# A change to a kernel

A Trainium2 kernel in raw Bass. Each change is traced through the code before it is run; then its result is given, and at the end why.

## The inputs

From the reference program:

~~~python
kernel_name = 'mk_decoder_preln_d1_seqx_r2_2d5325'
~~~

The reference program's inputs, by name, type and shape:

~~~text
x: float32 [4, 2048, 512]
ctx_1024: float32 [4, 128, 512]
mask_BxS2_bf1: bool [4, 128]
L0_attn_qkv_w: float32 [1536, 512]
L0_attn_qkv_b: float32 [1536]
L0_attn_out_w: float32 [512, 512]
L0_attn_out_b: float32 [512]
L0_xattn_Wq: float32 [512, 512]
L0_xattn_bq: float32 [512]
L0_xattn_Wk: float32 [512, 512]
L0_xattn_bk: float32 [512]
L0_xattn_Wv: float32 [512, 512]
L0_xattn_bv: float32 [512]
L0_xattn_Wo: float32 [512, 512]
L0_xattn_bo: float32 [512]
L0_ffn_Win: float32 [512, 64]
L0_ffn_bin_: float32 [64]
L0_ffn_W1: float32 [64, 16]
L0_ffn_b1: float32 [64, 16]
L0_ffn_W2: float32 [64, 16]
L0_ffn_b2: float32 [64]
L0_ffn_Wout: float32 [64, 512]
L0_ffn_bout: float32 [512]
~~~

## The kernel

This version passes the check below. Parts that the changes do not touch are left out, as marked.

~~~python
from contextlib import ExitStack
import numpy as np
import concourse.bass as bass
from concourse import mybir
F32 = mybir.dt.float32
F32R = mybir.dt.float32r
F16 = mybir.dt.float16
U8 = mybir.dt.uint8
ALU = mybir.AluOpType
ACT = mybir.ActivationFunctionType
AX = mybir.AxisListType
P = 128
D = 512
DK = D // P
R = 4
S = 2048
H = 16
DH = D // H
C = 128
TILES = S // P
SCALE = DH ** -0.5
EPS = 1e-5
# ... lines 23 to 30 left out
def wait(eng, sem, count):
    if isinstance(count, int) and count <= 0:
        return
    eng.wait_ge(sem, count)
def wait_each(eng, *pairs):
    pairs = [(sem, count if isinstance(count, int) else eng.snap(count)) for sem, count in pairs]
    for sem, count in pairs:
        wait(eng, sem, count)
def bcast(ap, n):
    return ap.rearrange("p (a b) -> p a b", b=1).to_broadcast([ap.shape[0], ap.shape[1], n])
def run_steps(eng, step, last):
    for j in (-1, 0, 1, 2):
        step(j, j % 2)
    with eng.Fori(0, (TILES - 4) // 2) as i:
        step(2 * i + 3, 1)
# ... lines 46 to 56 stand in the diff
            return stack.enter_context(nc.sbuf_tensor(name, shape, dt))
        def sem(name):
            return stack.enter_context(nc.semaphore(name))
        ctx = sb("ctx", [P, R, D])
        raw = [sb(f"raw{i}", [P, DK, D]) for i in range(STAGES)]
        wkv = [[sb(f"wkv{i}_{h}", [P, DK, D], F32R) for h in range(2)] for i in range(2)]
# ... lines 63 to 68 left out
        mask = sb("mask", [P, R * C])
        bkv = sb("bkv", [P, 2, DK])
# ... lines 71 to 76 stand in the diff
        in_raw = [sem(f"in_raw{i}") for i in range(STAGES)]
        zeroed, ident_ready = sem("zeroed"), sem("ident_ready")
        w_hi, w_lo = sem("w_hi"), sem("w_lo")
        trans, t_hi, t_lo = sem("trans"), sem("t_hi"), sem("t_lo")
        kvt_done, kvt_sb = sem("kvt_done"), sem("kvt_sb")
        k_masked, k_hi, k_lo = sem("k_masked"), sem("k_hi"), sem("k_lo")
        bk_scaled, mask_f, mask_inv, fill_ready, mask_rows = (
# ... lines 84 to 98 stand in the diff
            sp.dma_start(ctx[:, :, :], ctx_in.rearrange("b c d -> c b d")).then_inc(in_ctx, 16)
            for n, (src, _, _) in enumerate(pieces):
                wait(sp, w_lo, n - STAGES + 1)
                sp.dma_start(raw[n % STAGES][:, :, :],
# ... lines 103 to 116 left out
            sp.wait_ge(kv_out, 16 * (2 * R + 2))
        @block.gpsimd
        def _(pool):
            nc.gpsimd.memset(ident[:, :], 0.0).then_inc(zeroed, 1)
# ... lines 121 to 126 stand in the diff
            pe.wait_ge(in_ctx, 16)
            for k in range(DK):
# ... lines 129 to 138 stand in the diff
                        for a, b in PASSES:
                            last = nc.tensor.matmul(ps[m][:, :], wkv[i][a][:, k, m * P:(m + 1) * P],
                                                    ctxT[b][:, k, :], start=(n == 0), stop=(n == 11))
                            n += 1
# ... lines 143 to 148 stand in the diff
                        last.then_inc(v_trans, 1)
        @block.scalar
        def _(act):
            act.dma_start(mask8[:, :], mask_in.rearrange("b c -> (b c)").rearrange("(o n) -> o n", o=1).to_broadcast([P, R * C])
# ... lines 153 to 177 stand in the diff
                nc.scalar.activation(kvT[:, m, :], ps[m][:, :], ACT.Identity, bias=bkv[:, 1, m:m + 1]
                                     ).then_inc(kvt_sb, 1)
            for r in range(R):
                act.wait_ge(v_trans, r + 1)
                nc.scalar.activation(vparts[:, r, 0, :], pv[r][:, :], ACT.Copy).then_inc(v_h, 1)
        @block.vector
        def _(dve):
            def split_lo(n):
                dve.wait_ge(w_hi, n + 1)
                nc.vector.tensor_tensor(pieces[n][2], raw[n % STAGES][:, :, :], pieces[n][1].bitcast(F32),
                                        ALU.subtract).then_inc(w_lo, 1)
# ... lines 189 to 197 left out
            for k in range(DK):
                dve.wait_ge(t_hi, k + 1)
                nc.vector.tensor_tensor(ctxT[1][:, k, :], ps[k][:, :], ctxT[0][:, k, :].bitcast(F32),
                                        ALU.subtract).then_inc(t_lo, 1)
            dve.wait_ge(in_mask, 16)
# ... lines 203 to 212 stand in the diff
                nc.vector.tensor_copy(khi[:, m, :], kvT[:, m, :]).then_inc(k_hi, 1)
                dve.wait_ge(k_hi, m + 1)
                nc.vector.tensor_tensor(klo[:, m, :], kvT[:, m, :], khi[:, m, :].bitcast(F32),
                                        ALU.subtract).then_inc(k_lo, 1)
            nc.vector.tensor_scalar(mask[:, :], mask[:, :], -1.0, 1.0, ALU.mult, ALU.add).then_inc(mask_inv, 1)
# ... lines 218 to 228 stand in the diff
                dve.wait_ge(v_max, 2 * m + 1)
                nc.vector.tensor_scalar(vscale[:, m:m + 1], vscale[:, m:m + 1], 1e-30, None, ALU.max).then_inc(v_max, 1)
                dve.wait_ge(v_max, 2 * m + 2)
# ... lines 232 to 237 stand in the diff
                                        ALU.subtract).then_inc(v_l, 1)
def self_block(nc, x_in, x1_dram, w_in, keep):
    with ExitStack() as stack:
        def sb(name, shape, dt=F32):
# ... lines 242 to 253 stand in the diff
        prod_pool = sb("prod_pool", [P, 2, D])
        attn = sb("attn", [P, R, D])
        aT = [[sb(f"aT{b}_{h}", [P, DK, P], F32R) for h in range(2)] for b in range(2)]
        logit = sb("logit", [P, R, R, H])
        prob = sb("prob", [P, R, R, H])
        top = sb("top", [P, R, H])
        total = sb("total", [P, R, H])
        stats = sb("stats", [P, R, 6])
        mv = sb("mv", [P, R, 2])
        vare = sb("vare", [P, R])
        rstd = sb("rstd", [P, R])
        nmr = sb("nmr", [P, R])
        half = sb("half", [P, R])
        tb = [stack.enter_context(nc.psum_tensor(f"tb{i}", [P, 512], F32)) for i in range(2)]
        qb = [stack.enter_context(nc.psum_tensor(f"qb{i}", [P, 512], F32)) for i in range(4)]
        ob = [stack.enter_context(nc.psum_tensor(f"ob{i}", [P, 512], F32)) for i in range(2)]
        x_in_sem = [keep["x_in"], sem("x_in1")]
        x1_out = [sem(f"x1_out{p}") for p in range(2)]
        consts, fill_set = sem("consts"), sem("fill_set")
# ... lines 273 to 280 stand in the diff
        pv_mul, pv_half, attn_dve = sem("pv_mul"), sem("pv_half"), sem("attn_dve")
# ... lines 282 to 288 stand in the diff
        stage_win, stage_wf = xn[:, :, 0:2 * M], xn[:, :, 2 * M:2 * M + P]
        pieces = [([(qk[:, 0, :, :], w_in["wq"].rearrange(blocks, p=P))], keep["wq"], qk[:, 0, :, :]),
                  ([(qk[:, 1, :, :], w_in["wo"].rearrange(blocks, p=P))], keep["wo"], qk[:, 1, :, :]),
                  ([(stage_win[:, :, M * z:M * z + M], w_in["win"].rearrange(blocks, p=P)) for z in range(2)],
# ... lines 293 to 295 left out
        def wait_x(eng, j, p, shift):
            q = (p + shift) % 2
            count = 16 * ((j + shift) // 2 + 1) if isinstance(j, int) else 8 * (j + shift - q) + 16
            eng.wait_ge(x_in_sem[q], count)
        block = stack.enter_context(nc.Block())
        @block.sync
        def _(sp):
# ... lines 303 to 313 stand in the diff
                    for n, (loads, _, _) in enumerate(pieces):
                        for dst, part in loads:
                            sp.dma_start(dst, part).then_inc(in_w[n], 16)
# ... lines 317 to 319 left out
                    sp.dma_start(x[0][:, :, :],
                                 x1_dram[0, 0:R * P, :].rearrange("(t p) d -> p t d", p=P)).then_inc(keep["x1_in"], 16)
                if has(j, -1):
                    at = rows(j - 1)
# ... lines 324 to 330 stand in the diff
        def _(pool):
# ... lines 332 to 338 stand in the diff
                    nc.gpsimd.tensor_tensor(
# ... lines 340 to 344 left out
                    dst = attn[:, t, :] if s == 0 else prod_pool[:, 0, :]
                    nc.gpsimd.tensor_tensor(dst, prod_pool[:, 0, :], prod_pool[:, 1, :],
                                            ALU.add).then_inc(pool_step, 1)
                pool.wait_ge(pool_step, base + 4)
                nc.gpsimd.tensor_tensor(attn[:, t, :], attn[:, t, :], prod_pool[:, 0, :],
# ... lines 350 to 371 stand in the diff
                    else:
                        wait(pool, x1_out[p], 8 * (j - p))
                    wait_x(pool, j, p, 0)
# ... lines 375 to 397 stand in the diff
                if not has(j):
                    return
# ... lines 400 to 408 stand in the diff
                        last = nc.tensor.matmul(qb[g % 4][:, :], xT[p][a][:, k, t * P:(t + 1) * P],
                                                wqkv[b][:, k, c * D:(c + 1) * D],
                                                start=(n == 0), stop=(n == 11))
                        n += 1
                last.then_inc(qkv_psum, 1)
            def transpose_row(bank, src, t):
                for k in range(DK):
                    last = nc.tensor.transpose(tb[bank][:, k * P:(k + 1) * P], src[:, t, k * P:(k + 1) * P],
# ... lines 417 to 422 stand in the diff
                    a = j - 1
                    if t < 2:
# ... lines 425 to 470 stand in the diff
                    return
                a_ = j - 1
                wait(pe, at_lo, R * a_ + t + 1)
                wait(pe, x1_done, R * a_ + t - 1)
                n = 0
                for k in range(DK):
                    for a, b in PASSES:
                        last = nc.tensor.matmul(ob[t % 2][:, :], aT[t % 2][a][:, k, :],
# ... lines 479 to 485 stand in the diff
                def a_hi(t):
                    if not has(j, -1):
                        return
                    a = j - 1
# ... lines 490 to 496 stand in the diff
                    tok = slice(t * P, (t + 1) * P)
# ... lines 498 to 516 stand in the diff
                    loads, (whi, _), staging = pieces[n]
                    act.wait_ge(in_w[n], 16 * len(loads))
                    act.wait_ge(qkv_psum, N_QKV * TILES)
                    for k in range(DK):
                        if n == 1:
                            last = nc.scalar.activation(whi[:, k, :], staging[:, k, :], ACT.Copy,
                                                        scale=keep["vscale"][:, k:k + 1])
# ... lines 524 to 532 stand in the diff
                    wait_x(act, j, p, 1)
                    wait(act, xt_psum, R * (j + 1))
# ... lines 535 to 588 stand in the diff
                    wait(dve, qk_sum, R * (j + 1))
                    nc.vector.tensor_reduce(top[:, :, :], logit[:, :, :, :].rearrange("p t s h -> p t h s"),
# ... lines 591 to 600 stand in the diff
                    wait(dve, exp_done, a + 1)
                    nc.vector.tensor_reduce(total[:, :, :], prob[:, :, :, :].rearrange("p t s h -> p t h s"),
                                            AX.X, ALU.add).then_inc(tot_done, 1)
# ... lines 604 to 618 stand in the diff
                                            bcast(prob[:, t, :, :].rearrange("p s h -> p (s h)"), DH),
                                            ALU.mult).then_inc(pv_mul, 1)
                def weigh_sum(t):
# ... lines 622 to 628 left out
                    nc.vector.tensor_tensor(attn[:, t, :], prod[:, 0, :], prod[:, 1, :],
                                            ALU.add).then_inc(attn_dve, 1)
                def a_lo(t):
                    if not has(j, -1):
# ... lines 633 to 641 stand in the diff
                    wait(dve, out_psum, R * a + t + 1)
                    wait(dve, res_done, a + 1)
                    nc.vector.tensor_tensor(xres[1 - p][:, t, :], ob[t % 2][:, :], xres[1 - p][:, t, :],
                                            ALU.add).then_inc(x1_done, 1)
                def split_lo(n):
                    if not is_step(j, TILES):
                        return
                    _, (whi, wlo), staging = pieces[n]
                    dve.wait_ge(w_hi, n + 1)
                    for k in range(DK):
                        if n == 1:
                            last = nc.vector.scalar_tensor_tensor(out=wlo[:, k, :], in0=staging[:, k, :],
                                                                  scalar=keep["vscale"][:, k:k + 1],
                                                                  in1=whi[:, k, :].bitcast(F32),
                                                                  op0=ALU.mult, op1=ALU.subtract)
# ... lines 657 to 713 stand in the diff
        turns += [("xT", 2 * t - 2), ("xT", 2 * t - 1)]
# ... lines 715 to 721 left out
TURNS = [turn for t in range(R) for turn in slot_turns(t)]
# ... lines 723 to 735 left out
    shift = {"pv": -(i == 0), "aT": -(i == 0), "wo": -(i < 2), "x2T": -(i < 3), "pT": 0,
             "xT": 1, "q": 1, "s": -1, "out": -2}[kind]
# ... lines 738 to 745 left out
    at = TURNS.index(turn) - 4
    while True:
        step, place = (j, at) if at >= 0 else (j - 1, at + len(TURNS))
        if isinstance(step, int) and step < -1:
            return None
        kind, i = TURNS[place]
# ... lines 752 to 756 left out
def cross_block(nc, x1_dram, scratch, w_in, b_in, out, keep):
    with ExitStack() as stack:
        def sb(name, shape, dt=F32):
            return stack.enter_context(nc.sbuf_tensor(name, shape, dt))
        def sem(name):
            return stack.enter_context(nc.semaphore(name))
        ident, vscale = keep["ident"], keep["vscale"]
# ... lines 764 to 770 left out
        ones = sb("ones", [P, P], F32R)
# ... lines 772 to 777 left out
        xn = sb("xn_c", [P, 2, D])
        xT = [sb(f"xT_c{h}", [P, DK, 4 * P], F32R) for h in range(2)]
        q = [sb(f"q{h}", [P, DK, 4 * P], F32R) for h in range(2)]
        prob = sb("prob_c", [P, H, C])
        pT = [sb(f"pT{h}", [C, H, P], F16) for h in range(2)]
        attn = sb("attn_c", [P, D])
# ... lines 784 to 791 left out
        total = sb("total_c", [P, 2, H])
        rtotal = sb("rtotal", [P, H])
        half = sb("half_c", [P, R])
        stats, mv, vare, rstd = (sb(f"{n}_c", sh) for n, sh in
                                 (("stats", [P, R, 6]), ("mv", [P, R, 2]), ("vare", [P, R]), ("rstd", [P, R])))
# ... lines 797 to 802 left out
        hi = {k: sem(f"hi_{k}") for k in ("xT", "x2T", "aT", "pT", "q")}
# ... lines 804 to 807 left out
        bn_done, mv_done, var_done, rstd_done, xm_done, xn_done, res_done = (
            sem(f"c_{n}") for n in ("bn", "mv", "var", "rstd", "xm", "xn", "res"))
# ... lines 810 to 843 left out
            def step(j, p):
                if has(j, 1) and not is_step(j, -1):
                    at = tokens((j + 1) * (R * P), R * P)
                    wait_each(sp, (xn_done, R * (j + 1)), (res_done, R * (j + 1)))
                    sp.dma_start(x1[:, :, :], x1_flat[at, :].rearrange("(t p) d -> p t d", p=P)).then_inc(x1_in, 16)
                if active(j - 1, "out", 3):
                    store(j - 1, 1 - p, 3)
                for t in range(R - 1):
                    if active(j, "out", t):
                        store(j, p, t)
                if has(j, 1):
                    load_ctx(j + 1, 1 - p)
# ... lines 856 to 974 left out
                            transpose_tile(bank(j, p, ("xT", i)), xn[:, i % 2, :]).then_inc(psum["xT"], 1)
# ... lines 976 to 1197 left out
def build_program(nc, x, ctx, mask, w, b, out, debug_x1=None):
# ... lines 1199 to 1202 left out
    with ExitStack() as stack:
        def sb(name, shape, dt=F32):
            return stack.enter_context(nc.sbuf_tensor(name, shape, dt))
        keep = {"ident": sb("ident", [P, P]), "vscale": sb("vscale", [P, DK])}
        keep["x_tile"] = sb("x_tile0", [P, R, D])
        keep["x_in"] = stack.enter_context(nc.semaphore("x_in0"))
        keep["x1_in"] = stack.enter_context(nc.semaphore("x1_in"))
        keep["wqkv"] = [sb(f"wqkv{h}", [P, DK, 3 * D], F32R) for h in range(2)]
        for name, first, width in (("wq", 0, D), ("wo", D, D), ("win", 2 * D, 2 * M), ("wf", 2 * D + 2 * M, P)):
            keep[name] = [part[:, :, first:first + width] for part in keep["wqkv"]]
        with ExitStack() as stack1:
# ... lines 1214 to 1220 stand in the diff
        if debug_x1 is None:
            cross_block(nc, x1_dram, scratch, w, b, out, keep)
# ... lines 1223 to 1246 left out
    ctx = dram("in_ctx", given["ctx_1024"])
# ... lines 1248 to 1251 left out
~~~

## The check

Each version is built for the chip and then run in the instruction-level simulator with its race detector on. The run must end, and the outputs must be finite and agree with the reference within bounds. A version can fail by a data race, a semaphore race, a deadlock, NaN or inf, wrong values, a read of memory that it has not written, or a refusal by the build. The simulator fills memory that was never written with NaN and refuses most reads of bytes that still belong to an earlier tile.

## Change 1, to the kernel above

~~~diff
--- before.py
+++ after.py
@@ -46,11 +46,20 @@
         step(2 * i + 4, 0)
     for j in range(TILES - 1, last + 1):
         step(j, j % 2)
+def run_self_steps(eng, step):
+    for j in (-1, 0, 1, 2):
+        step(j, j % 2)
+    with eng.Fori(0, (TILES - 6) // 2) as i:
+        step(2 * i + 3, 1)
+        step(2 * i + 4, 0)
+    for j in range(TILES - 3, TILES + 1):
+        step(j, j % 2)
 def is_step(j, n):
     return isinstance(j, int) and j == n
 def has(j, shift=0):
     return not isinstance(j, int) or 0 <= j + shift < TILES
 STAGES = 4
+TB_TURNS = [("x", 0), ("x", 1), ("x", 2), ("x", 3), ("a", 0), ("a", 1), ("a", 2), ("a", 3)]
 def prepare_block(nc, x_in, ctx_in, mask_in, w_in, b_in, scratch, keep):
     with ExitStack() as stack:
         def sb(name, shape, dt=F32):
@@ -71,6 +80,9 @@
         rvs = sb("rvs", [P, DK])
         fill = sb("fill", [P, 1])
         maskfill = sb("maskfill", [P, R * C], F32R)
+        ones = sb("ones_w", [P, P])
+        part = ctx[:, 0:2, :]
+        shift = sb("shift", [P, 3, D])
         ps = [stack.enter_context(nc.psum_tensor(f"pp{i}", [P, 512], F32)) for i in range(4)]
         pv = [stack.enter_context(nc.psum_tensor(f"pvt{i}", [P, 512], F32)) for i in range(R)]
         in_ctx, in_mask, in_bkv, in_bias = sem("in_ctx"), sem("in_mask"), sem("in_bkv"), sem("in_bias")
@@ -84,15 +96,21 @@
             sem("bk_scaled"), sem("mask_f"), sem("mask_inv"), sem("fill_ready"), sem("mask_rows"))
         v_max, v_rcp, v_unit = sem("v_max"), sem("v_rcp"), sem("v_unit")
         v_trans, v_h, v_l = sem("v_trans"), sem("v_h"), sem("v_l")
-        kv_out, bias_ready = sem("kv_out"), sem("bias_ready")
+        kv_out = sem("kv_out")
+        part_sum, col_in, col_sum, shift_ready, w_fixed = (
+            sem("part_sum"), sem("col_in"), sem("col_sum"), sem("shift_ready"), sem("w_fixed"))
+        b_scaled, ones_ready = sem("b_scaled"), sem("ones_ready")
         ident, wqkv, wout = keep["ident"], keep["wqkv"], keep["wout"]
-        bqkv, bout, vscale = keep["bqkv"], keep["bout"], keep["vscale"]
+        bout, vscale = keep["bout"], keep["vscale"]
         k_dram, v_dram = scratch["k"], scratch["v"]
-        pieces = ([(w_in["wk"], wkv[0][0][:, :, :], wkv[0][1][:, :, :]),
-                   (w_in["wv"], wkv[1][0][:, :, :], wkv[1][1][:, :, :])]
-                  + [(w_in["wqkv"][:, c * D:(c + 1) * D], wqkv[0][:, :, c * D:(c + 1) * D],
-                      wqkv[1][:, :, c * D:(c + 1) * D]) for c in range(3)]
-                  + [(w_in["wout"], wout[0][:, :, :], wout[1][:, :, :])])
+        def chunk(c):
+            cols = slice(c * D, (c + 1) * D)
+            return w_in["wqkv"][:, cols], wqkv[0][:, :, cols], wqkv[1][:, :, cols]
+        pieces = [(w_in["wk"], wkv[0][0][:, :, :], wkv[0][1][:, :, :]), chunk(0), chunk(1),
+                  (w_in["wv"], wkv[1][0][:, :, :], wkv[1][1][:, :, :]), chunk(2),
+                  (w_in["wout"], wout[0][:, :, :], wout[1][:, :, :])]
+        KV_PIECE = (0, 3)
+        QKV_PIECE = (1, 2, 4)
         block = stack.enter_context(nc.Block())
         @block.sync
         def _(sp):
@@ -121,6 +139,27 @@
             pool.wait_ge(zeroed, 1)
             nc.gpsimd.affine_select(out=ident[:, :], in_=ident[:, :], compare_op=ALU.not_equal, fill=1.0,
                                     base=0, pattern=[[-1, P]], channel_multiplier=1).then_inc(ident_ready, 1)
+            nc.gpsimd.memset(ones[:, :], 1.0).then_inc(ones_ready, 1)
+            def column_part(c):
+                n = QKV_PIECE[c]
+                pool.wait_ge(in_raw[n % STAGES], 16 * (n // STAGES + 1))
+                wait(pool, col_sum, c)
+                pool.wait_ge(trans, DK)
+                nc.gpsimd.tensor_tensor(part, raw[n % STAGES][:, 0:2, :], raw[n % STAGES][:, 2:4, :],
+                                        ALU.add).then_inc(part_sum, 1)
+                pool.wait_ge(part_sum, c + 1)
+                nc.gpsimd.tensor_tensor(ctx[:, 0, :], ctx[:, 0, :], ctx[:, 1, :], ALU.add).then_inc(col_in, 1)
+            def shift_weights(c):
+                n = QKV_PIECE[c]
+                pool.wait_ge(shift_ready, c + 1)
+                nc.gpsimd.tensor_tensor(raw[n % STAGES][:, :, :], raw[n % STAGES][:, :, :],
+                                        shift[:, c:c + 1, :].to_broadcast([P, DK, D]), ALU.add).then_inc(w_fixed, 1)
+            column_part(0)
+            column_part(1)
+            shift_weights(0)
+            shift_weights(1)
+            column_part(2)
+            shift_weights(2)
         @block.tensor
         def _(pe):
             pe.wait_ge(ident_ready, 1)
@@ -129,10 +168,19 @@
                 for r in range(R):
                     last = nc.tensor.transpose(ps[k][:, r * C:(r + 1) * C], ctx[:, r, k * P:(k + 1) * P], ident[:, :])
                 last.then_inc(trans, 1)
+            def column_sum(c):
+                pe.wait_ge(ones_ready, 1)
+                pe.wait_ge(col_in, c + 1)
+                nc.tensor.matmul(pv[c][:, :], ones[:, :], ctx[:, 0, :], start=True, stop=True).then_inc(col_sum, 1)
+            column_sum(0)
             pe.wait_ge(t_lo, DK)
             for i in range(2):
-                pe.wait_ge(w_lo, i + 1)
+                pe.wait_ge(w_lo, KV_PIECE[i] + 1)
                 for m in range(DK):
+                    if i == 0 and m == 2:
+                        column_sum(1)
+                    if i == 1 and m == 2:
+                        column_sum(2)
                     wait(pe, kvt_sb, DK * (i - 1) + m + 1)
                     n = 0
                     for k in range(DK):
@@ -143,6 +191,7 @@
                     last.then_inc(kvt_done, 1)
             for m in range(DK):
                 pe.wait_ge(v_unit, m + 1)
+                pe.wait_ge(shift_ready, 3)
                 for r in range(R):
                     last = nc.tensor.transpose(pv[r][:, m * P:(m + 1) * P], kvT[:, m, r * C:(r + 1) * C], ident[:, :])
                     if m == DK - 1:
@@ -153,25 +202,27 @@
                           ).then_inc(in_mask, 16)
             for i, name in enumerate(("bk", "bv")):
                 act.dma_start(bkv[:, i, :], b_in[name]).then_inc(in_bkv, 16)
-            act.dma_start(bqkv[:, :], b_in["bqkv"].rearrange("(o n) -> o n", o=1).to_broadcast([P, 3 * D])
-                          ).then_inc(in_bias, 16)
+            act.dma_start(shift[:, :, :].rearrange("p c n -> p (c n)"),
+                          b_in["bqkv"].rearrange("(o n) -> o n", o=1).to_broadcast([P, 3 * D])).then_inc(in_bias, 16)
             act.dma_start(bout[:, :], b_in["bout"].rearrange("(o n) -> o n", o=1).to_broadcast([P, D])
                           ).then_inc(in_bias, 16)
             def split_hi(n):
                 act.wait_ge(in_raw[n % STAGES], 16 * (n // STAGES + 1))
+                if n in QKV_PIECE:
+                    act.wait_ge(w_fixed, QKV_PIECE.index(n) + 1)
                 nc.scalar.activation(pieces[n][1], raw[n % STAGES][:, :, :], ACT.Copy).then_inc(w_hi, 1)
             for k in range(DK):
                 act.wait_ge(trans, k + 1)
                 nc.scalar.activation(ctxT[0][:, k, :], ps[k][:, :], ACT.Copy).then_inc(t_hi, 1)
-            for n in range(4):
+            for n in range(2):
                 split_hi(n)
             act.wait_ge(bk_scaled, 1)
             for m in range(DK):
                 act.wait_ge(kvt_done, m + 1)
                 nc.scalar.activation(kvT[:, m, :], ps[m][:, :], ACT.Identity, bias=bkv[:, 0, m:m + 1],
                                      scale=SCALE).then_inc(kvt_sb, 1)
-                if m + 4 < len(pieces):
-                    split_hi(m + 4)
+                if m + 2 < len(pieces):
+                    split_hi(m + 2)
             for m in range(DK):
                 act.wait_ge(kvt_done, DK + m + 1)
                 act.wait_ge(k_lo, m + 1)
@@ -203,10 +254,20 @@
             nc.vector.tensor_copy(mask[:, :], mask8[:, :]).then_inc(mask_f, 1)
             dve.wait_ge(in_bkv, 32)
             nc.vector.tensor_scalar(bkv[:, 0, :], bkv[:, 0, :], SCALE, None, ALU.mult).then_inc(bk_scaled, 1)
-            for n in range(4):
-                split_lo(n)
+            dve.wait_ge(in_bias, 32)
+            nc.vector.tensor_scalar(shift[:, :, :], shift[:, :, :], 1.0 / D, None, ALU.mult).then_inc(b_scaled, 1)
+            def column_shift(c):
+                dve.wait_ge(b_scaled, 1)
+                dve.wait_ge(col_sum, c + 1)
+                nc.vector.scalar_tensor_tensor(out=shift[:, c, :], in0=pv[c][:, :], scalar=-1.0 / D, in1=shift[:, c, :],
+                                               op0=ALU.mult, op1=ALU.add).then_inc(shift_ready, 1)
+            split_lo(0)
+            column_shift(0)
             dve.wait_ge(mask_f, 1)
             for m in range(DK):
+                if m == 2:
+                    column_shift(1)
+                    split_lo(1)
                 dve.wait_ge(kvt_sb, m + 1)
                 nc.vector.tensor_tensor(kvT[:, m, :], kvT[:, m, :], mask[:, :], ALU.mult).then_inc(k_masked, 1)
                 dve.wait_ge(k_masked, m + 1)
@@ -218,11 +279,11 @@
             dve.wait_ge(mask_inv, 1)
             dve.wait_ge(fill_ready, 3)
             nc.vector.tensor_scalar(maskfill[:, :], mask[:, :], fill[:, 0:1], None, ALU.mult).then_inc(mask_rows, 1)
-            dve.wait_ge(in_bias, 32)
-            nc.vector.tensor_scalar(bqkv[:, 0:D], bqkv[:, 0:D], SCALE, None, ALU.mult).then_inc(bias_ready, 1)
+            split_lo(2)
+            split_lo(3)
             for m in range(DK):
-                if m + 4 < len(pieces):
-                    split_lo(m + 4)
+                if m == 2:
+                    column_shift(2)
                 dve.wait_ge(kvt_sb, DK + m + 1)
                 nc.vector.tensor_reduce(vscale[:, m:m + 1], kvT[:, m, :], AX.X, ALU.max,
                                         apply_absolute_value=True).then_inc(v_max, 1)
@@ -232,6 +293,8 @@
                 nc.vector.reciprocal(rvs[:, m:m + 1], vscale[:, m:m + 1]).then_inc(v_rcp, 1)
                 dve.wait_ge(v_rcp, m + 1)
                 nc.vector.tensor_scalar(kvT[:, m, :], kvT[:, m, :], rvs[:, m:m + 1], None, ALU.mult).then_inc(v_unit, 1)
+            split_lo(4)
+            split_lo(5)
             for r in range(R):
                 dve.wait_ge(v_h, r + 1)
                 nc.vector.tensor_tensor(vparts[:, r, 1, :], pv[r][:, :], vparts[:, r, 0, :],
@@ -242,12 +305,11 @@
             return stack.enter_context(nc.sbuf_tensor(name, shape, dt))
         def sem(name):
             return stack.enter_context(nc.semaphore(name))
-        ident, wqkv, wout, bqkv, bout = keep["ident"], keep["wqkv"], keep["wout"], keep["bqkv"], keep["bout"]
+        ident, wqkv, wout, bout = keep["ident"], keep["wqkv"], keep["wout"], keep["bout"]
         x = [keep["x_tile"], sb("x_tile1", [P, R, D])]
         xres = [sb(f"xres{p}", [P, R, D]) for p in range(2)]
         xn = sb("xn", [P, R, D])
         xT = [[sb(f"xT{p}_{h}", [P, DK, R * P], F32R) for h in range(2)] for p in range(2)]
-        xT_raw = sb("xT_raw", [P, 2, DK, P])
         qk = sb("qk", [P, 2, R, D])
         v = sb("v", [P, R, D])
         prod = sb("prod", [P, R, D])
@@ -273,8 +335,8 @@
         bn_done, mv_done, var_done, rstd_done, nmr_done, xn_done = (
             sem("bn_done"), sem("mv_done"), sem("var_done"), sem("rstd_done"), sem("nmr_done"), sem("xn_done"))
         res_done = sem("res_done")
-        xt_psum, xt_hi, xt_raw, xt_lo = sem("xt_psum"), sem("xt_hi"), sem("xt_raw"), sem("xt_lo")
-        qkv_psum, qk_sb, v_raw, v_sb = sem("qkv_psum"), sem("qk_sb"), sem("v_raw"), sem("v_sb")
+        xt_psum, xt_hi, xt_lo = sem("xt_psum"), sem("xt_hi"), sem("xt_lo")
+        qkv_psum, qkv_sb, nmr_raw = sem("qkv_psum"), sem("qkv_sb"), sem("nmr_raw")
         qk_mul, qk_sum, top_done, sub_done, exp_done, tot_done, rcp_done, prob_done = (
             sem("qk_mul"), sem("qk_sum"), sem("top_done"), sem("sub_done"), sem("exp_done"), sem("tot_done"),
             sem("rcp_done"), sem("prob_done"))
@@ -282,7 +344,7 @@
         pool_step, attn_pool = sem("pool_step"), sem("attn_pool")
         at_psum, at_hi, at_lo = sem("at_psum"), sem("at_hi"), sem("at_lo")
         out_psum, x1_done = sem("out_psum"), sem("x1_done")
-        N_QK, N_QKV = 2 * R, 3 * R
+        N_QKV = 3 * R
         in_w = [sem(f"in_w{i}") for i in range(4)]
         w_hi, w_lo = sem("cw_hi"), sem("cw_lo")
         blocks = "(k p) n -> p k n"
@@ -303,11 +365,11 @@
             def rows(j):
                 return bass.ds(j * P, P) if isinstance(j, int) else bass.ds(sp.snap(j * P), P)
             def step(j, p):
-                if has(j, 1) and not is_step(j, -1):
-                    at = rows(j + 1)
-                    wait_each(sp, (xn_done, R * j), (res_done, j))
-                    sp.dma_start(x[1 - p][:, :, :],
-                                 x_in[:, at, :].rearrange("t p d -> p t d")).then_inc(x_in_sem[1 - p], 16)
+                if has(j, 2):
+                    at = rows(j + 2)
+                    wait_each(sp, (xn_done, R * (j + 1)), (res_done, j + 1))
+                    sp.dma_start(x[p][:, :, :],
+                                 x_in[:, at, :].rearrange("t p d -> p t d")).then_inc(x_in_sem[p], 16)
                 if is_step(j, TILES):
                     sp.wait_ge(qk_sum, R * TILES)
                     sp.wait_ge(xt_psum, R * TILES)
@@ -324,7 +386,7 @@
                     wait(sp, x1_done, R * j)
                     sp.dma_start(x1_dram[:, at, :].rearrange("t p d -> p t d"),
                                  xres[1 - p][:, :, :]).then_inc(x1_out[1 - p], 16)
-            run_steps(sp, step, TILES)
+            run_self_steps(sp, step)
             for p in range(2):
                 sp.wait_ge(x1_out[p], 16 * (TILES // 2))
         @block.gpsimd
@@ -332,7 +394,7 @@
             def weigh(a, t):
                 base = 8 * a + 4 * (t - 2)
                 wait(pool, prob_done, a + 1)
-                wait(pool, v_sb, R * (a + 1))
+                wait(pool, qkv_sb, N_QKV * (a + 1))
                 wait(pool, at_psum, R * (a - 1) + t + 1)
                 for s in (0, 2):
                     wait(pool, pool_step, base + s)
@@ -350,22 +412,13 @@
                                         ALU.add).then_inc(attn_pool, 1)
                 pool.wait_ge(attn_pool, 2 * a + t - 1)
             def step(j, p):
-                def x_lo(t):
-                    if not has(j, 1):
-                        return
-                    tok = slice(t * P, (t + 1) * P)
-                    wait(pool, xt_raw, R * (j + 1) + t + 1)
-                    nc.gpsimd.tensor_tensor(xT[1 - p][1][:, :, tok], xT_raw[:, t % 2, :, :],
-                                            xT[1 - p][0][:, :, tok].bitcast(F32),
-                                            ALU.subtract).then_inc(xt_lo, 1)
-                def v_bias(t):
-                    if not has(j):
-                        return
-                    wait(pool, v_raw, R * j + t + 1)
-                    nc.gpsimd.tensor_tensor(v[:, t, :], v[:, t, :], bqkv[:, 2 * D:3 * D],
-                                            ALU.add).then_inc(v_sb, 1)
+                if has(j, 1):
+                    wait(pool, var_done, j + 2)
+                    wait(pool, xn_done, R * (j + 1))
+                    nc.gpsimd.tensor_tensor(rstd[:, :], vare[:, :], half[:, :], ALU.pow).then_inc(rstd_done, 1)
                 if has(j, -1):
                     weigh(j - 1, 2)
+                    weigh(j - 1, 3)
                 if has(j):
                     if isinstance(j, int):
                         wait(pool, x1_out[p], 16 * (j // 2))
@@ -375,23 +428,9 @@
                     for t in range(R):
                         last = nc.gpsimd.tensor_tensor(xres[p][:, t, :], x[p][:, t, :], bout[:, :], ALU.add)
                     last.then_inc(res_done, 1)
-                if has(j, -1):
-                    weigh(j - 1, 3)
-                if has(j, 1):
-                    wait(pool, var_done, j + 2)
-                    wait(pool, xn_done, R * (j + 1))
-                    nc.gpsimd.tensor_tensor(rstd[:, :], vare[:, :], half[:, :], ALU.pow).then_inc(rstd_done, 1)
-                x_lo(0)
-                v_bias(0)
-                v_bias(1)
-                x_lo(1)
-                v_bias(2)
-                x_lo(2)
-                x_lo(3)
-                v_bias(3)
             nc.gpsimd.memset(half[:, :], -0.5).then_inc(consts, 1)
             pool.wait_ge(consts, 1)
-            run_steps(pool, step, TILES)
+            run_self_steps(pool, step)
         @block.tensor
         def _(pe):
             def products(j, p, g):
@@ -400,9 +439,7 @@
                 c, t = g // R, g % R
                 if c == 0:
                     wait(pe, xt_lo, R * j + t + 1)
-                    wait(pe, v_raw, R * j + t - 3)
-                else:
-                    wait(pe, qk_sb, N_QK * j + g - 3)
+                wait(pe, qkv_sb, N_QKV * j + g - 3)
                 n = 0
                 for k in range(DK):
                     for a, b in PASSES:
@@ -417,6 +454,13 @@
                                                ident[:, :])
                 return last
             def step(j, p):
+                def turn_free(n):
+                    kind, t = TB_TURNS[n - 2] if n >= 2 else TB_TURNS[n + 6]
+                    at = j if n >= 2 else j - 1
+                    if kind == "a":
+                        wait(pe, at_lo, R * (at - 1) + t + 1) if has(at, -1) else None
+                    else:
+                        wait(pe, xt_lo, R * (at + 1) + t + 1) if has(at, 1) and not is_step(at, -2) else None
                 def attn_T(t):
                     if not has(j, -1):
                         return
@@ -425,46 +469,32 @@
                         wait(pe, attn_dve, 2 * a + t + 1)
                     else:
                         wait(pe, attn_pool, 2 * a + t - 1)
-                    if t < 2 and has(j):
-                        wait(pe, xt_raw, R * j + t + 3)
-                    elif t < 2:
-                        wait(pe, at_lo, R * (a - 1) + t + 3)
-                    elif t == 2:
-                        wait(pe, at_lo, R * a + 1)
-                    elif has(j, 1):
-                        wait(pe, xt_raw, R * (j + 1) + 1)
-                    else:
-                        wait(pe, at_lo, R * a + 2)
-                    transpose_row((0, 1, 0, 1)[t], attn, t).then_inc(at_psum, 1)
+                    n = TB_TURNS.index(("a", t))
+                    turn_free(n)
+                    transpose_row(n % 2, attn, t).then_inc(at_psum, 1)
                 def xn_T(t):
                     if not has(j, 1):
                         return
                     wait(pe, xn_done, R * (j + 1) + t + 1)
-                    if t == 2:
-                        wait(pe, xt_raw, R * (j + 1) + 2)
-                    elif has(j, -1):
-                        wait(pe, at_lo, R * (j - 1) + (2, 3, 0, 4)[t])
-                    elif t == 3:
-                        wait(pe, xt_raw, R * (j + 1) + 1)
-                    else:
-                        wait(pe, xt_raw, R * j + 4 - t)
-                    transpose_row((1, 0, 0, 1)[t], xn, t).then_inc(xt_psum, 1)
-                for g in range(9):
+                    n = TB_TURNS.index(("x", t))
+                    turn_free(n)
+                    transpose_row(n % 2, xn, t).then_inc(xt_psum, 1)
+                for g in range(4):
                     products(j, p, g)
+                for t in range(R):
+                    products(j, p, R + t)
+                    xn_T(t)
                 attn_T(0)
-                products(j, p, 9)
+                products(j, p, 8)
                 attn_T(1)
                 output_projection(j, 0)
+                products(j, p, 9)
                 attn_T(2)
-                xn_T(0)
+                output_projection(j, 1)
                 products(j, p, 10)
-                xn_T(1)
-                output_projection(j, 1)
                 attn_T(3)
+                output_projection(j, 2)
                 products(j, p, 11)
-                xn_T(2)
-                output_projection(j, 2)
-                xn_T(3)
                 output_projection(j, 3)
             def output_projection(j, t):
                 if not has(j, -1):
@@ -479,7 +509,7 @@
                                                 wout[b][:, k, :], start=(n == 0), stop=(n == 11))
                         n += 1
                 last.then_inc(out_psum, 1)
-            run_steps(pe, step, TILES)
+            run_self_steps(pe, step)
         @block.scalar
         def _(act):
             def step(j, p):
@@ -490,7 +520,7 @@
                     wait(act, at_psum, R * a + t + 1)
                     wait(act, out_psum, R * a + t - 1)
                     nc.scalar.activation(aT[t % 2][0][:, :, :].rearrange("p k n -> p (k n)"),
-                                         tb[(0, 1, 0, 1)[t]][:, :], ACT.Copy).then_inc(at_hi, 1)
+                                         tb[TB_TURNS.index(("a", t)) % 2][:, :], ACT.Copy).then_inc(at_hi, 1)
                 def x_hi(t):
                     if not has(j, 1):
                         return
@@ -498,19 +528,21 @@
                     if t == 0:
                         wait(act, qkv_psum, N_QKV * j)
                     wait(act, xt_psum, R * (j + 1) + t + 1)
-                    bank = tb[(1, 0, 0, 1)[t]][:, :]
+                    bank = tb[TB_TURNS.index(("x", t)) % 2][:, :]
                     nc.scalar.activation(xT[1 - p][0][:, :, tok], bank, ACT.Copy).then_inc(xt_hi, 1)
-                    wait(act, xt_lo, R * (j + 1) + t - 1)
-                    nc.scalar.activation(xT_raw[:, t % 2, :, :].rearrange("p k n -> p (k n)"), bank,
-                                         ACT.Copy).then_inc(xt_raw, 1)
-                def take_v(t):
+                def take(g):
                     if not has(j):
                         return
-                    if t == 0:
+                    c, t = g // R, g % R
+                    if g == 0:
+                        wait(act, qk_sum, R * j)
+                    if g == 2 * R:
                         wait(act, attn_pool, 2 * j)
                         wait(act, attn_dve, 2 * j)
-                    wait(act, qkv_psum, N_QKV * j + 2 * R + t + 1)
-                    nc.scalar.activation(v[:, t, :], qb[t][:, :], ACT.Copy).then_inc(v_raw, 1)
+                    wait(act, qkv_psum, N_QKV * j + g + 1)
+                    dst = v[:, t, :] if c == 2 else qk[:, c, t, :]
+                    nc.scalar.activation(dst, qb[g % 4][:, :], ACT.Copy,
+                                         scale=SCALE if c == 0 else 1.0).then_inc(qkv_sb, 1)
                 def split_hi(n):
                     if not is_step(j, TILES):
                         return
@@ -524,9 +556,8 @@
                         elif k == 0:
                             last = nc.scalar.activation(whi, staging, ACT.Copy)
                     last.then_inc(w_hi, 1)
-                a_hi(0)
-                split_hi(0)
-                split_hi(1)
+                take(0)
+                take(1)
                 if has(j, 1):
                     wait(act, nmr_done, j + 2)
                     wait(act, rstd_done, j + 2)
@@ -535,54 +566,65 @@
                     for t in range(R):
                         nc.scalar.activation(xn[:, t, :], x[1 - p][:, t, :], ACT.Identity, bias=nmr[:, t:t + 1],
                                              scale=rstd[:, t:t + 1]).then_inc(xn_done, 1)
-                a_hi(1)
+                take(2)
+                take(3)
+                split_hi(0)
+                split_hi(1)
+                for t in range(R):
+                    take(R + t)
+                    x_hi(t)
                 split_hi(2)
                 split_hi(3)
-                a_hi(2)
-                x_hi(0)
-                take_v(0)
-                take_v(1)
-                x_hi(1)
-                a_hi(3)
-                take_v(2)
-                x_hi(2)
-                take_v(3)
-                x_hi(3)
+                for t in range(R):
+                    a_hi(t)
+                    take(2 * R + t)
                 if has(j):
                     wait(act, sub_done, j + 1)
                     nc.scalar.activation(prob[:, :, :, :], prob[:, :, :, :], ACT.Exp).then_inc(exp_done, 1)
-            run_steps(act, step, TILES)
+            run_self_steps(act, step)
         @block.vector
         def _(dve):
             def step(j, p):
                 a = j - 1
-                def take_qk(g):
+                def score_mul(t):
                     if not has(j):
                         return
-                    c, t = g // R, g % R
-                    wait(dve, qkv_psum, N_QKV * j + g + 1)
-                    if g == 0:
-                        wait(dve, qk_sum, R * j)
-                    dst = qk[:, c, t, :]
-                    if c == 0:
-                        nc.vector.scalar_tensor_tensor(out=dst, in0=qb[g % 4][:, :], scalar=SCALE, in1=bqkv[:, 0:D],
-                                                       op0=ALU.mult, op1=ALU.add).then_inc(qk_sb, 1)
-                    else:
-                        nc.vector.tensor_tensor(dst, qb[g % 4][:, :], bqkv[:, c * D:(c + 1) * D],
-                                                ALU.add).then_inc(qk_sb, 1)
-                def scores(t):
-                    if not has(j):
-                        return
                     n = t + 1
-                    wait(dve, qk_sb, N_QK * j + R + t + 1)
+                    wait(dve, qkv_sb, N_QKV * j + R + t + 1)
                     wait(dve, qk_sum, R * j + t)
                     wait(dve, attn_dve, 2 * j)
                     nc.vector.tensor_tensor(prod[:, 0:n, :], qk[:, 1, 0:n, :],
                                             qk[:, 0, t:t + 1, :].to_broadcast([P, n, D]), ALU.mult).then_inc(qk_mul, 1)
+                def score_sum(t):
+                    if not has(j):
+                        return
+                    n = t + 1
                     wait(dve, qk_mul, R * j + t + 1)
                     nc.vector.tensor_reduce(logit[:, t, 0:n, :].rearrange("p s h -> p (s h)"),
                                             prod[:, 0:n, :].rearrange("p s (h d) -> p (s h) d", d=DH),
                                             AX.X, ALU.add).then_inc(qk_sum, 1)
+                def stats_of(n, ahead):
+                    wait_x(dve, j, p, ahead)
+                    for t in range(R):
+                        last = nc.vector.bn_stats(stats[:, t, :], x[(p + ahead) % 2][:, t, :])
+                    last.then_inc(bn_done, 1)
+                    wait(dve, bn_done, n + 1)
+                def variance_of(n):
+                    for t in range(R):
+                        last = nc.vector.bn_aggr(mv[:, t, :], stats[:, t, :])
+                    last.then_inc(mv_done, 1)
+                    wait(dve, mv_done, n + 1)
+                    wait(dve, rstd_done, n)
+                    nc.vector.tensor_scalar(vare[:, :], mv[:, :, 1], EPS, None, ALU.add).then_inc(var_done, 1)
+                def shift_mean():
+                    if not has(j, 1):
+                        return
+                    wait(dve, rstd_done, j + 2)
+                    wait(dve, xn_done, R * (j + 1))
+                    nc.vector.scalar_tensor_tensor(out=nmr[:, :], in0=mv[:, :, 0], scalar=-1.0, in1=rstd[:, :],
+                                                   op0=ALU.mult, op1=ALU.mult).then_inc(nmr_raw, 1)
+                    wait(dve, nmr_raw, j + 2)
+                    nc.vector.tensor_scalar(nmr[:, :], nmr[:, :], 1.0, None, ALU.add).then_inc(nmr_done, 1)
                 def softmax_top():
                     if not has(j):
                         return
@@ -591,10 +633,9 @@
                                             AX.X, ALU.max).then_inc(top_done, 1)
                     wait(dve, top_done, j + 1)
                     wait(dve, attn_pool, 2 * j)
-                    for t in range(R):
-                        last = nc.vector.tensor_tensor(prob[:, t, :, :], logit[:, t, :, :],
-                                                       top[:, t:t + 1, :].to_broadcast([P, R, H]), ALU.subtract)
-                    last.then_inc(sub_done, 1)
+                    nc.vector.tensor_tensor(prob[:, :, :, :], logit[:, :, :, :],
+                                            top[:, :, :].rearrange("p t (o h) -> p t o h", o=1)
+                                            .to_broadcast([P, R, R, H]), ALU.subtract).then_inc(sub_done, 1)
                 def softmax_norm():
                     if not has(j, -1):
                         return
@@ -604,15 +645,14 @@
                     wait(dve, tot_done, a + 1)
                     nc.vector.reciprocal(total[:, :, :], total[:, :, :]).then_inc(rcp_done, 1)
                     wait(dve, rcp_done, a + 1)
-                    for t in range(R):
-                        last = nc.vector.tensor_tensor(prob[:, t, :, :], prob[:, t, :, :],
-                                                       total[:, t:t + 1, :].to_broadcast([P, R, H]), ALU.mult)
-                    last.then_inc(prob_done, 1)
+                    nc.vector.tensor_tensor(prob[:, :, :, :], prob[:, :, :, :],
+                                            total[:, :, :].rearrange("p t (o h) -> p t o h", o=1)
+                                            .to_broadcast([P, R, R, H]), ALU.mult).then_inc(prob_done, 1)
                 def weigh_mul(t):
                     if not has(j, -1):
                         return
                     wait(dve, prob_done, a + 1)
-                    wait(dve, v_sb, R * (a + 1))
+                    wait(dve, qkv_sb, N_QKV * (a + 1))
                     wait(dve, attn_dve, 2 * a + t)
                     nc.vector.tensor_tensor(prod[:, :, :].rearrange("p s (h d) -> p (s h) d", d=DH),
                                             v[:, :, :].rearrange("p s (h d) -> p (s h) d", d=DH),
@@ -633,9 +673,18 @@
                         return
                     wait(dve, at_hi, R * a + t + 1)
                     nc.vector.tensor_tensor(aT[t % 2][1][:, :, :].rearrange("p k n -> p (k n)"),
-                                            tb[(0, 1, 0, 1)[t]][:, :],
+                                            tb[TB_TURNS.index(("a", t)) % 2][:, :],
                                             aT[t % 2][0][:, :, :].rearrange("p k n -> p (k n)").bitcast(F32),
                                             ALU.subtract).then_inc(at_lo, 1)
+                def x_lo(t):
+                    if not has(j, 1):
+                        return
+                    tok = slice(t * P, (t + 1) * P)
+                    wait(dve, xt_hi, R * (j + 1) + t + 1)
+                    nc.vector.tensor_tensor(xT[1 - p][1][:, :, tok],
+                                            tb[TB_TURNS.index(("x", t)) % 2][:, :].rearrange("p (k n) -> p k n", n=P),
+                                            xT[1 - p][0][:, :, tok].bitcast(F32),
+                                            ALU.subtract).then_inc(xt_lo, 1)
                 def take_x1(t):
                     if not has(j, -1):
                         return
@@ -657,57 +706,47 @@
                         elif k == 0:
                             last = nc.vector.tensor_tensor(wlo, staging, whi.bitcast(F32), ALU.subtract)
                     last.then_inc(w_lo, 1)
+                if is_step(j, -1):
+                    stats_of(0, 1)
+                    variance_of(0)
                 softmax_norm()
-                take_qk(0)
+                shift_mean()
                 weigh_mul(0)
-                take_qk(1)
                 weigh_sum(0)
                 weigh_mul(1)
-                take_qk(2)
                 weigh_sum(1)
-                take_qk(3)
-                if has(j, 1):
-                    wait_x(dve, j, p, 1)
-                    for t in range(R):
-                        last = nc.vector.bn_stats(stats[:, t, :], x[1 - p][:, t, :])
-                    last.then_inc(bn_done, 1)
-                    wait(dve, bn_done, j + 2)
-                take_qk(4)
-                if has(j, 1):
-                    for t in range(R):
-                        last = nc.vector.bn_aggr(mv[:, t, :], stats[:, t, :])
-                    last.then_inc(mv_done, 1)
-                    wait(dve, mv_done, j + 2)
-                    wait(dve, rstd_done, j + 1)
-                    nc.vector.tensor_scalar(vare[:, :], mv[:, :, 1], EPS, None, ALU.add).then_inc(var_done, 1)
-                take_qk(5)
-                scores(0)
-                take_qk(6)
-                scores(1)
-                take_qk(7)
-                a_lo(0)
-                if has(j, 1):
-                    wait(dve, rstd_done, j + 2)
-                    wait(dve, xn_done, R * (j + 1))
-                    nc.vector.scalar_tensor_tensor(out=nmr[:, :], in0=mv[:, :, 0], scalar=-1.0, in1=rstd[:, :],
-                                                   op0=ALU.mult, op1=ALU.mult).then_inc(nmr_done, 1)
-                scores(2)
-                a_lo(1)
+                x_lo(0)
+                score_mul(0)
+                score_sum(0)
+                x_lo(1)
+                score_mul(1)
+                x_lo(2)
+                score_sum(1)
                 split_lo(0)
                 split_lo(1)
+                x_lo(3)
+                a_lo(0)
+                score_mul(2)
+                a_lo(1)
+                score_sum(2)
+                take_x1(0)
+                score_mul(3)
                 a_lo(2)
-                take_x1(0)
-                scores(3)
+                take_x1(1)
+                score_sum(3)
+                a_lo(3)
                 softmax_top()
-                take_x1(1)
-                a_lo(3)
                 split_lo(2)
                 split_lo(3)
+                if has(j, 2):
+                    stats_of(j + 2, 2)
                 take_x1(2)
+                if has(j, 2):
+                    variance_of(j + 2)
                 take_x1(3)
             nc.vector.memset(logit[:, :, :, :], CAUSAL_FILL).then_inc(fill_set, 1)
             dve.wait_ge(fill_set, 1)
-            run_steps(dve, step, TILES)
+            run_self_steps(dve, step)
 def slot_turns(t):
     turns = [("out", t), ("pv", t)]
     if t in (1, 2):
@@ -1214,7 +1253,6 @@
             def sb1(name, shape, dt=F32):
                 return stack1.enter_context(nc.sbuf_tensor(name, shape, dt))
             keep["wout"] = [sb1(f"wout{h}", [P, DK, D], F32R) for h in range(2)]
-            keep["bqkv"] = sb1("bqkv", [P, 3 * D])
             keep["bout"] = sb1("bout", [P, D])
             prepare_block(nc, x, ctx, mask, w, b, scratch, keep)
             self_block(nc, x, x1_dram, w, keep)
~~~

### Trace

1. The hunks, in order.
- `run_self_steps` peels -1..2, loops (16-6)//2 = 5 trips over steps 3..12, then peels 13..16. `TB_TURNS` is added.
- Prepare: new SBUF `ones_w` [128,128], `shift` [128,3,512], and `part`, a view of `ctx[:, 0:2, :]`. New semaphores are `part_sum`, `col_in`, `col_sum`, `shift_ready`, `w_fixed`, `b_scaled`, `ones_ready`. `bias_ready` goes. `pieces` is reordered to wk, chunk 0, chunk 1, wv, chunk 2, wout, with `QKV_PIECE = (1, 2, 4)`.
- Pool: `column_part` and `shift_weights`. PE: `column_sum` into `pv[c]`. ACT: `split_hi` gains a `w_fixed` wait and its order moves. DVE: `column_shift`, with moved `split_lo` calls.
- Self block: `bqkv`, `xT_raw` and the Pool bias adds go. `take` on ACT evacuates all of QKV under `qkv_sb`. `x_lo` moves to DVE. `tb` turns follow `TB_TURNS`. Statistics run one step earlier. `nmr` gains +1.0.

2. Arithmetic of the new scheme. `column_sum` forms ones.T @ ctx[:, 0, :], and `ctx[:, 0, :]` holds the sum of the four row blocks of the weight chunk, so every partition of `pv[c]` has the column sum. `column_shift` gives shift = -colsum/D + b/D. After the shift each column sums to b. The normalized row sums to nearly zero, so (xn + 1) @ W' gives xn @ W + b. The +1.0 on `nmr` and the loss of `bqkv` agree. SCALE now applies to the whole q in `take` when c == 0, as before.

3. Space. Prepare gains 512 B for `ones_w` and 6144 B for `shift` per partition, and the dropped `bqkv` returns 3 * 512 * 4 = 6144 B. Self loses `xT_raw`, 2*4*128*4 = 4096 B. Growth is 512 B.

4. Is `ctx` overwritten while PE still transposes it? `pool.wait_ge(trans, DK)` requires all four groups, and `trans` rides on the last transpose of each. Matmuls complete in program order by the Trainium skill's TensorE page. `column_part(1)` also has `wait(pool, col_sum, 1)`, so the first sum has been read. Pool to Pool: `pool.wait_ge(part_sum, c + 1)` stands between the two adds. Closed.

5. Does Pool change a raw stage that another engine reads? Chunk 0 is in raw[1]. `shift_weights(0)` waits for shift_ready 1, which follows col_sum 1, which follows col_in 1. ACT reads only after w_fixed 1, and DVE reads after w_hi 2. Piece 4 enters raw[0] after w_lo 1, and Pool waits for in_raw[0] >= 32. Ordered.

6. Operands. `pv` is read by DVE as its one PSUM tensor in `scalar_tensor_tensor`; `shift` is SBUF. Pool touches only SBUF. The fp32 ones matmul writes 512 columns, one bank. These are legal. `ones` is written under `ones_ready`, which PE waits for. `shift` is filled by DMA and covered by `dve.wait_ge(in_bias, 32)`.

7. Waits around the start, run by hand. PE issues the transposes, trans = 4. Pool: `column_part(0)` after in_raw[1] >= 16, col_in = 1. PE: `column_sum(0)`, col_sum = 1. ACT: four t_hi, then `split_hi(0)`, w_hi = 1. It then enters `split_hi(1)`, which needs w_fixed >= 1. DVE: four t_lo, the mask, the bias scaling, `split_lo(0)` (w_lo = 1), then `column_shift(0)` on col_sum 1, shift_ready = 1.

Pool meanwhile does `column_part(1)` (col_in = 2), then `shift_weights(0)`, w_fixed = 1. ACT finishes `split_hi(1)`, w_hi = 2. Nothing blocks here.

8. The first K trips. PE has t_lo 4 and w_lo 1. For m = 0 and m = 1, `wait(pe, kvt_sb, DK * (i - 1) + m + 1)` has counts -3 and -2, so it is skipped. kvt_done reaches 2, and at m == 2 `column_sum(1)` finds col_in 2, so col_sum = 2. PE goes on to kvt_done 4, its K counts all non-positive.

ACT at m = 0: kvt_done 1 is there, `nc.scalar.activation(kvT[:, m, :] ...` gives kvt_sb = 1. It then runs `if m + 2 < len(pieces): split_hi(m + 2)`, that is `split_hi(2)`. Piece 2 is chunk 1, so `act.wait_ge(w_fixed, QKV_PIECE.index(n) + 1)` asks w_fixed >= 2.

9. Who raises w_fixed to 2? Pool's `shift_weights(1)`, which first does `pool.wait_ge(shift_ready, 2)`. The second shift_ready increment is in DVE's `column_shift(1)`, placed under `if m == 2:` in the K loop. Can DVE reach m == 2?

At m = 0 `dve.wait_ge(kvt_sb, 1)` is met, and the masking, khi and klo finish without ACT: k_hi and k_lo wait on DVE's own increments. At m = 1 `dve.wait_ge(kvt_sb, m + 1)` asks kvt_sb >= 2. The second kvt_sb increment is ACT's activation at m = 1, which stands after `split_hi(2)` in the ACT stream.

10. Does another increment break this? The printed increments of kvt_sb are the two ACT loops; the second stands still later. shift_ready comes only from `column_shift`, whose calls are before the K loop (c = 0), at its m == 2, and in the later loop (c = 2). w_fixed comes only from Pool's `shift_weights`, in order 0, 1, 2. The left-out DVE lines stand before `column_shift` is defined.

The cycle is: ACT `split_hi(2)` needs w_fixed 2; Pool needs shift_ready 2; DVE is at m = 1 needing kvt_sb 2; ACT would give that only after `split_hi(2)`. No DMA timing alters it, since each link is a queue position or a wait. PE then stalls too, as the V half needs `w_lo` >= 4 while w_lo stays at 1, and SP cannot load piece 5, which needs w_lo 2.

11. The remaining places, briefly. In self, PE's `wait(pe, qkv_sb, N_QKV * j + g - 3)` matches four `qb` banks: g = 4 asks 12j + 1, the evacuation of g = 0. `turn_free` for ("x", 2), n = 2, looks up ("x", 0) in bank 0 of the same step, and `x_lo` waits for `xt_hi`, so `xt_lo` covers both readers. The TILES arithmetic of `run_self_steps` covers -1..16 with the right parities. Self is never reached in any case.

12. Weighing. No race was seen on the instructions that run before the stop, and the new operands raise no refusal. The cycle of steps 8 to 10 is met in the prepare block on every schedule: ACT at w_fixed 2, Pool at shift_ready 2, DVE at kvt_sb 2. The forecast is a hang, found when no engine can advance.

Verdict before the run: it deadlocks (chance of passing: 3 in 100).

### Result

The version deadlocked.

~~~text
DeadlockException: Deadlock detected!
simulate(): machine quiescent with 13 timeline(s) still parked — deadlock:
  Core 0: DVE waits for ACT, ACT waits for PL, PL waits for DVE.
  The program has branches, so an instruction said to be still to come may never run.
  Core 0: DVE is stuck at I-362 (TensorTensor, kernel.py:272): kvt_sb (Sem118) is 1 and must be >= 2. ACT I-290 (Activation, kernel.py:222) would add 1, but comes 1 instruction after I-288, where ACT is stuck; 6 more instructions would add to it.
  Core 0: ACT is stuck at I-288 (Activation, kernel.py:213): w_fixed (Sem138) is 1 and must be >= 2. PL I-98 (TensorTensor, kernel.py:155) would add 1, but PL is stuck at it; 1 more instruction would add to it.
  Core 0: PL i
~~~

## Trying a fix

Step 9 found it: DVE lacks kvt_sb 2, ACT and Pool (PL) w_fixed 2; the cut third line is likely shift_ready. The same slip recurs at `split_hi(4)`: w_fixed 3 needs `column_shift(2)`, after kvt_sb 6. Each split must follow the evacuations its shift needs.

~~~diff
--- before.py
+++ after.py
@@ -222,6 +222,6 @@
                 nc.scalar.activation(kvT[:, m, :], ps[m][:, :], ACT.Identity, bias=bkv[:, 0, m:m + 1],
                                      scale=SCALE).then_inc(kvt_sb, 1)
-                if m + 2 < len(pieces):
-                    split_hi(m + 2)
+                if m in (1, 2):
+                    split_hi(m + 1)
             for m in range(DK):
                 act.wait_ge(kvt_done, DK + m + 1)
@@ -229,4 +229,6 @@
                 nc.scalar.activation(kvT[:, m, :], ps[m][:, :], ACT.Identity, bias=bkv[:, 1, m:m + 1]
                                      ).then_inc(kvt_sb, 1)
+                if m >= 2:
+                    split_hi(m + 2)
             for r in range(R):
                 act.wait_ge(v_trans, r + 1)
~~~

ACT gives kvt_sb 2 before `split_hi(2)` and kvt_sb 7 before `split_hi(4)`, so DVE reaches both shifts. Pieces 0 to 5 still split once, in order; `split_lo(3)` finds w_hi 4 before the V products. No storage or count changes. The self block now runs for the first time; its `tb` turns and early statistics recount cleanly, but a hidden fault there, or in unprinted lines, remains the main risk. Chance of passing: 80 in 100.

The patched version passed the check.

The pass confirms that the reordered prepare block and the self block end within bounds; it was not run on a chip, and neither hunk was tested alone. The patch cures the fault; it places `split_hi(4)` after kvt_sb 7, where 6 suffices. "ACT and Pool (PL) w_fixed 2" misreads Pool: it raises w_fixed and waits for shift_ready 2. By the printed code, moving `column_shift(1)` ahead of DVE's K loop would also break the first cycle; that was not run.

## Why change 1 failed

The rule is in-order queues plus waits, from the code and the message: an engine may not wait for a count whose chain of increments runs through one that it makes later in its own order. It decides the printed cycle and the one at `split_hi(4)`, which was recounted from the code and not run.

The passing kernel's `split_hi` had no `w_fixed` wait. A chip would be harmed: these semaphore waits could never be met, so it would hang.

The trace in hindsight. The forecast of a deadlock was right, and steps 8 to 10 decided it. The message confirms the ACT and DVE counts and Pool's place in the cycle. Its "6 more instructions" agrees with eight kvt_sb increments in all: one done, one next, six after.

The trace did not go on to the next cycle, `split_hi(4)` at ACT's m = 2. Step 10 placed left-out DVE lines before `column_shift` is defined, which the printed order supports. The rest of the prepare block and the self block of step 11 were first run in the patched version, and its pass is consistent with step 11's reading.

To carry over. When a change adds a wait to work interleaved in one engine's loop, follow the awaited semaphore through every engine to its increment, and check that no link stands behind an increment that the waiting engine makes later in its own order. Repeat this for each trip, since removing one cycle can leave another.
